# A change to a kernel

A Trainium2 kernel in raw Bass. Each change is traced through the code before it is run; then its result is given, and at the end why.

## The inputs

From the reference program:

~~~python
kernel_name = 'mk_lm_tower_d1_tok_ids2048_r4_fe0bb3'
~~~

The reference program's inputs, by name, type and shape:

~~~text
x: int32 [2, 1024]
L0_tok_hot_token_ids: int32 [8000]
L0_tok_hot_emb_w: float32 [8000, 512]
L0_tok_cold_emb_w: float32 [24000, 128]
L0_tok_proj_w: float32 [512, 128]
L0_attn_w_project: float32 [1536, 512]
L0_attn_w_out: float32 [512, 512]
L0_ffn_Wr: float32 [16, 512]
L0_ffn_bias: float32 [16]
L0_ffn_Wg: float32 [16, 512, 256]
L0_ffn_Wu: float32 [16, 512, 256]
L0_ffn_Wd: float32 [16, 256, 512]
L0_ffn_sWg: float32 [512, 256]
L0_ffn_sWu: float32 [512, 256]
L0_ffn_sWd: float32 [256, 512]
~~~

## The kernel

This version passes the check below. Parts that the changes do not touch are left out, as marked.

~~~python
from contextlib import ExitStack
import concourse.bass as bass
from concourse import mybir
F32 = mybir.dt.float32
F32R = mybir.dt.float32r
BF16 = mybir.dt.bfloat16
I32 = mybir.dt.int32
U32 = mybir.dt.uint32
ALU = mybir.AluOpType
ACT = mybir.ActivationFunctionType
AX = mybir.AxisListType
P = 128
VOCAB, NUM_HOT, NUM_COLD = 32000, 8000, 24000
BATCH, SEQ, D = 2, 1024, 512
T = BATCH * SEQ
NT = T // P
KC = D // P
LATENT = 128
HEADS, HD = 16, 32
GROUPS, GH = HEADS // 4, 4
ATT_SCALE = float(HD) ** -0.5
QT = SEQ // P
LN_EPS = 1e-5
E, TOPK, FF = 16, 2, 256
W_EPS = 1e-9
HI = VOCAB // 256
HOT_P, HOT_C = 125, 64
SKIP = 100000.0
TILES = TOPK * T // P + E - 1
WRING = 4
LAG = 4
SPLIT0 = 5
SLOT_RING = 6
SLOT0 = 6
FILL0 = NT // BATCH + 3
PSLOTS = 2
GATHER_AHEAD = 4
ZERO_PARTS = 4
class Chain:
    def __init__(self, eng, sem, start=0):
        self.eng, self.sem, self.n = eng, sem, start
    def __call__(self, ins):
        ins.then_inc(self.sem, 1)
        self.n = self.n + 1
        self.eng.wait_ge(self.sem, self.n)
def build(nc, a, out):
    ctx = ExitStack()
    with ctx:
        def sb(name, shape, dt=F32, where=ctx):
            return where.enter_context(nc.sbuf_tensor(name, shape, dt))
        def sem(name):
            return ctx.enter_context(nc.semaphore(name))
        ident = sb("ident", [P, P])
        ident_bf = sb("ident_bf", [P, P], BF16)
        tri_bf = sb("tri_bf", [P, P], BF16)
        ones_bf = sb("ones_bf", [P, P], BF16)
        mask_bf = sb("mask_bf", [P, P], BF16)
        iota_bf = sb("iota_bf", [P, 256], BF16)
        half_neg = sb("half_neg", [P, 1])
        iota_e = sb("iota_e", [P, E])
        iota_p128 = sb("iota_p128", [P, T // P])
        iota_j = sb("iota_j", [P, TILES])
        iota_f = sb("iota_f", [P, P])
        tok_no1 = sb("tok_no1", [P, NT])
        upto_e = sb("upto_e", [P, E, E])
        psum = ctx.enter_context(nc.psum_tensor("psum", [P, 8, 512], F32))
        def bank(i, n=1):
            return psum[:, i:i + n, :].rearrange("p a n -> p (a n)")
        xn2_dram = nc.dram_tensor("xn2_scratch", [T, D], F32, kind="Internal").ap()
        h_dram = nc.dram_tensor("h_scratch", [T, D], F32, kind="Internal").ap()
# ... lines 71 to 117 left out
        attnT = sb("attnT", [P, GROUPS * T])
# ... lines 119 to 124 left out
        q_stack, k_stack, v_unit = [], [], []
# ... lines 126 to 129 left out
        nmax = ak("nmax", [P, 4])
# ... lines 131 to 244 left out
        s_yadd = sem("y_added")
# ... lines 246 to 255 left out
        s_M = sem("row_max_ready")
# ... lines 257 to 301 left out
        BATCHES = 4
        PER = NT // BATCHES
        HEAD = 16
        STACKED = 16 * 8 * GH
        STEPS = QT * GH
        FILLS = 6
        def turned_banks(i):
            return 1 if i < 4 else 2
        def copier(i, h, k):
            return "dve" if k else "act"
        banks = [(i, h, k) for i in range(QT) for h in range(GH) for k in range(turned_banks(i))]
        UB = len(banks)
        UCOPY = {e: sum(copier(*x) == e for x in banks) for e in ("act", "dve")}
        def bank_no(i, h, k):
            return banks.index((i, h, k))
        def copies(e, upto):
            return sum(copier(*x) == e for x in banks[:upto])
        def wait_bank_free(pe, u, n):
            m = n - 2
            x = banks[m % UB]
            v = u if m >= 0 else u - 1
            e = copier(*x)
            pe.wait_ge(s_Ca if e == "act" else s_Cd, HEAD + v * UCOPY[e] + copies(e, m % UB + 1))
        def load_w(sp, g):
            sp.dma_start(w_unit[:, :, :], a["wqkv"][g] if isinstance(g, int) else
                         a["wqkv"][bass.ds(g, 1), :, :, :].rearrange("o p k n -> (o p) k n")).then_inc(s_w, 16)
        def stack(sp, u, b, sides=(0, 1), first=False):
            if not first:
                sp.wait_ge(s_S, HEAD + (u - 1) * STEPS)
            for side in sides:
                st = (q_stack, k_stack)[side][b]
                sp.wait_ge(s_lo, HEAD + 4 * u + 2 * side + 2)
                for r in range(4):
                    low = r % 2 if side == 0 else r // 2
                    src = part_lo if low else part_hi
                    for h in range(GH):
                        sp.dma_start(st[32 * r:32 * r + 32, h, :].bitcast(F32),
                                     src[32 * h:32 * h + 32, side, :].bitcast(F32)).then_inc(s_stack[b], 16)
        def att_sp(sp):
            def group(g, last):
                stack(sp, 2 * g + 1, 1)
                if not last:
                    sp.wait_ge(s_fill, HEAD + 2 * FILLS * (g + 1))
                    load_w(sp, g + 1)
                    stack(sp, 2 * g + 2, 0)
            with sp.Fori(0, GROUPS - 1) as g:
                group(g, False)
            group(GROUPS - 1, True)
        def passed(pool):
            pool.sem_inc(s_passed, 1)
        def split_part(pool, u, b, side, half, loaded):
            c = slice(half * 512, half * 512 + 512)
            pool.wait_ge(s_fact if side == 0 else s_fdve, HEAD + 3 * u + half + 1)
            if loaded is not None:
                pool.wait_ge(s_stack[1 - b], loaded)
            passed(pool)
            pool.tensor_copy(part_hi[:, side, c], full[:, side, :]).then_inc(s_hi, 1)
            pool.wait_ge(s_hi, HEAD + 4 * u + 2 * side + half + 1)
            pool.tensor_tensor(part_lo[:, side, c], full[:, side, :],
                               part_hi[:, side, c].bitcast(F32), ALU.subtract).then_inc(s_lo, 1)
        def att_pool(pool):
            def split(u, b, loaded):
                for side in range(2):
                    for half in range(2):
                        split_part(pool, u, b, side, half, loaded)
            def group(g, last):
                split(2 * g + 1, 1, STACKED * (g + 1))
                if not last:
                    split(2 * g + 2, 0, STACKED * (g + 1))
            with pool.Fori(0, GROUPS - 1) as g:
                group(g, False)
            group(GROUPS - 1, True)
        def fill_evac(eng, who, u, f, b):
            src = bank(7)
            n = HEAD + FILLS * u + f + 1
            if f in (0, 1) and who == "act":
                eng.wait_ge(s_fill, n)
                eng.wait_ge(s_lo, HEAD + 4 * u + (f if f else -2))
                eng.activation(full[:, 0, :], src, ACT.Copy, scale=-ATT_SCALE).then_inc(s_fact, 1)
            if f in (2, 3) and who == "dve":
                eng.wait_ge(s_fill, n)
                eng.wait_ge(s_lo, HEAD + 4 * u + (3 if f == 3 else 0))
                eng.tensor_copy(full[:, 1, :], src).then_inc(s_fdve, 1)
            if f in (4, 5) and who == ("act", "dve")[f - 4]:
                eng.wait_ge(s_fill, n)
                eng.wait_ge(s_PV, HEAD + (u - 1) * QT)
                dst = v_unit[b][:, 4 * (f - 4):4 * (f - 4) + 4, :].rearrange("p a n -> p (a n)")
                if who == "act":
                    eng.copy(dst, src).then_inc(s_fact, 1)
                else:
                    eng.tensor_copy(dst, src).then_inc(s_fdve, 1)
        def fill_piece(pe, u, b, f, k, loads):
            if k == 0:
# ... lines 395 to 397 left out
            if f < 4:
                side, half = f // 2, f % 2
                t0 = b * SEQ + half * 512
                mm = pe.matmul(bank(7), w_unit[:, k, side * P:(side + 1) * P], xnT[:, k, t0:t0 + 512],
                               start=(k == 0), stop=(k == KC - 1), skip_group_check=True)
            else:
                t0 = b * SEQ + ((f - 4) * 4 + k) * P
                for c in range(KC):
                    mm = pe.matmul(bank(7)[:, k * P:(k + 1) * P], xnT[:, c, t0:t0 + P],
                                   w_unit[:, c, 2 * P:3 * P], start=(c == 0), stop=(c == KC - 1))
            if k == KC - 1:
                mm.then_inc(s_fill, 1)
        def att_pe(pe):
            def scores(u, b, n):
                i, h = n // GH, n % GH
                pe.wait_ge(s_E, HEAD + u * STEPS + n - 1)
                dst = bank(2 * (n % 2), 2)
                qs = q_stack[b][:, h, i * P:(i + 1) * P]
                for c0 in range(0, (i + 1) * P, 512):
                    c1 = min(max((i + 1) * P, c0 + 256), c0 + 512)
                    own = c0 <= i * P < c1
                    mm = pe.matmul(dst[:, c0:c1], qs, k_stack[b][:, h, c0:c1], start=True, stop=not own)
                    if own:
                        mm = pe.matmul(dst[:, i * P:(i + 1) * P], ident_bf[:, :], mask_bf[:, :], start=False,
                                       stop=True)
                mm.then_inc(s_S, 1)
            def turn(u, n):
                i, h = n // GH, n % GH
                pe.wait_ge(s_E, HEAD + u * STEPS + n + 1)
                for k in range(turned_banks(i)):
                    m = bank_no(i, h, k)
                    wait_bank_free(pe, u, m)
                    for j in range(4 * k, min(4 * k + 4, i + 1)):
                        mm = pe.transpose(bank(4 + m % 2)[:, (j - 4 * k) * P:(j - 4 * k + 1) * P],
                                          probs[n % PSLOTS][:, j * P:(j + 1) * P], ident[:, :])
                    mm.then_inc(s_T, 1)
            def heads(u, b, i):
                last = bank_no(i, GH - 1, turned_banks(i) - 1) + 1
                for e, s in (("act", s_Ca), ("dve", s_Cd)):
                    pe.wait_ge(s, HEAD + u * UCOPY[e] + copies(e, last))
                pe.wait_ge(s_AT, HEAD + u * QT + i)
                for j in range(i + 1):
                    for h in range(GH):
                        pe.matmul(bank(6)[32 * h:32 * h + 32, 0:P], v_unit[b][:, j, 32 * h:32 * h + 32],
                                  probsT[i % 2][:, h, j * P:(j + 1) * P], start=(j == 0), stop=(j == i))
                pe.wait_ge(s_Z, HEAD + u * QT + i + 1)
                pe.transpose(bank(6)[:, P:2 * P], z_inv[:, i % 2, :, :].rearrange("p h d -> p (h d)"),
                             ident[:, :]).then_inc(s_PV, 1)
            def unit(u, b, g, prev, nxt):
                for n in range(STEPS):
                    if n + 1 < STEPS:
                        scores(u, b, n + 1)
                    elif nxt:
                        first_scores(u + 1, 1 - b, g + b)
                    if n >= 1:
                        turn(u, n - 1)
                    elif prev:
                        turn(u - 1, STEPS - 1)
                    if nxt and 0 <= (n - 2) // 5 < FILLS and (n - 2) % 5 < KC:
                        fill_piece(pe, u + 1, 1 - b, (n - 2) // 5, (n - 2) % 5, 16 * (g + 1 + b))
                    if n % GH == 2:
                        if n > GH:
                            heads(u, b, n // GH - 1)
                        elif prev:
                            heads(u - 1, 1 - b, QT - 1)
            def first_scores(u, b, g):
                pe.wait_ge(s_stack[b], STACKED * (g + 1))
                pe.wait_ge(s_fact, HEAD + 3 * u + 3)
                pe.wait_ge(s_fdve, HEAD + 3 * u + 3)
                scores(u, b, 0)
            first_scores(0, 0, 0)
            unit(0, 0, 0, False, True)
            with pe.Fori(0, GROUPS - 1) as g:
                unit(2 * g + 1, 1, g, True, True)
                unit(2 * g + 2, 0, g + 1, True, True)
            last = 2 * GROUPS - 1
            unit(last, 1, GROUPS - 1, True, False)
            turn(last, STEPS - 1)
            heads(last, 1, QT - 1)
        def copy_turned(eng, who, u, n):
            i, h = n // GH, n % GH
            for k in range(turned_banks(i)):
                if copier(i, h, k) != who:
                    continue
                m = bank_no(i, h, k)
                eng.wait_ge(s_T, HEAD + u * UB + m + 1)
                eng.wait_ge(s_PV, HEAD + u * QT + i - 1)
                c0, c1 = 4 * k * P, min(4 * k + 4, i + 1) * P
                dst, src = probsT[i % 2][:, h, c0:c1], bank(4 + m % 2)[:, 0:c1 - c0]
                if who == "act":
                    eng.copy(dst, src).then_inc(s_Ca, 1)
                else:
                    eng.tensor_copy(dst, src).then_inc(s_Cd, 1)
        def att_act(act):
            def exp(u, n):
                i, h = n // GH, n % GH
                act.wait_ge(s_M, HEAD + u * STEPS + n + 1)
                if n >= 2:
                    j, k = (n - 2) // GH, (n - 2) % GH
                    act.wait_ge(s_T, HEAD + u * UB + bank_no(j, k, turned_banks(j) - 1) + 1)
                else:
                    act.wait_ge(s_T, HEAD + u * UB - (2 if n == 0 else 0))
                act.wait_ge(s_Z, HEAD + u * QT + i - 1)
                act.activation(probs[n % PSLOTS][:, 0:(i + 1) * P], bank(2 * (n % 2), 2)[:, 0:(i + 1) * P], ACT.Exp,
                               bias=nmax[:, n % 4:n % 4 + 1], scale=-1.0,
                               accum_out=z_sum[:, i % 2, h:h + 1]).then_inc(s_E, 1)
            def z_row(u, i):
                act.wait_ge(s_PV, HEAD + u * QT + i + 1)
                act.wait_ge(s_AT, HEAD + u * QT + i - 1)
                act.copy(z_rows[:, i % 2, :], bank(6)[:, P:2 * P]).then_inc(s_ZR, 1)
            def unit(u, b, prev, nxt):
                for n in range(STEPS):
                    if n >= 2:
                        copy_turned(act, "act", u, n - 2)
                    elif prev:
                        copy_turned(act, "act", u - 1, STEPS + n - 2)
                    exp(u, n)
                    if nxt and (n - 2) % 5 == 4 % 5 and 0 <= (n - 2) // 5 - 0 < FILLS:
                        fill_evac(act, "act", u + 1, (n - 2) // 5 - 0, 1 - b)
                    if n % GH == 3:
                        if n > GH:
                            z_row(u, n // GH - 1)
                        elif prev:
                            z_row(u - 1, QT - 1)
            unit(0, 0, False, True)
            with act.Fori(0, GROUPS - 1) as g:
                unit(2 * g + 1, 1, True, True)
                unit(2 * g + 2, 0, True, True)
            last = 2 * GROUPS - 1
            unit(last, 1, True, False)
            for n in (STEPS - 2, STEPS - 1):
                copy_turned(act, "act", last, n)
            z_row(last, QT - 1)
        def att_dve(dve):
            def row_max(u, n):
                i = n // GH
                dve.wait_ge(s_S, HEAD + u * STEPS + n + 1)
                dve.wait_ge(s_E, HEAD + u * STEPS + n - 3)
                dve.tensor_reduce(nmax[:, n % 4:n % 4 + 1], bank(2 * (n % 2), 2)[:, 0:(i + 1) * P], AX.X,
                                  ALU.min).then_inc(s_M, 1)
            def z_invert(u, i):
                dve.wait_ge(s_E, HEAD + u * STEPS + GH * i + GH)
                dve.wait_ge(s_PV, HEAD + u * QT + i - 1)
                dve.reciprocal(z_rec[:, i % 2, :], z_sum[:, i % 2, :]).then_inc(s_Zr, 1)
                dve.wait_ge(s_Zr, HEAD + u * QT + i + 1)
                dve.tensor_copy(z_inv[:, i % 2, :, :],
                                z_rec[:, i % 2, :].unsqueeze(2).to_broadcast([P, GH, HD])).then_inc(s_Z, 1)
            def normalize(u, b, i, g):
                dve.wait_ge(s_ZR, HEAD + u * QT + i + 1)
                dst = attnT[:, bass.ds(g * T + (b * SEQ + i * P), P)]
                dve.tensor_tensor(dst, bank(6)[:, 0:P], z_rows[:, i % 2, :], ALU.mult).then_inc(s_AT, 1)
            def unit(u, b, g, pg, nxt):
                for n in range(STEPS):
                    row_max(u, n)
                    if nxt and (n - 2) % 5 == 4 % 5 and 0 <= (n - 2) // 5 - 0 < FILLS:
                        fill_evac(dve, "dve", u + 1, (n - 2) // 5 - 0, 1 - b)
                    if n >= 2:
                        copy_turned(dve, "dve", u, n - 2)
                    elif pg is not None:
                        copy_turned(dve, "dve", u - 1, STEPS + n - 2)
                    if n % GH == 0:
                        if n:
                            z_invert(u, n // GH - 1)
                        elif pg is not None:
                            z_invert(u - 1, QT - 1)
                    if n % GH == 3:
                        if n > GH:
                            normalize(u, b, n // GH - 1, g)
                        elif pg is not None:
                            normalize(u - 1, 1 - b, QT - 1, pg)
            unit(0, 0, 0, None, True)
            with dve.Fori(0, GROUPS - 1) as g:
                unit(2 * g + 1, 1, g, g, True)
                unit(2 * g + 2, 0, g + 1, g, True)
            last = 2 * GROUPS - 1
            unit(last, 1, GROUPS - 1, GROUPS - 1, False)
            for n in (STEPS - 2, STEPS - 1):
                copy_turned(dve, "dve", last, n)
            z_invert(last, QT - 1)
            normalize(last, 1, QT - 1, GROUPS - 1)
        def inv_std(pool, c):
            pool.wait_ge(s_var, c + 1)
            if c >= 2:
                pool.wait_ge(s_xn, c - 1)
            pool.tensor_tensor(rstd[:, c % 2:c % 2 + 1], mv[:, c % 2, 1:2], half_neg[:, :],
                               ALU.pow).then_inc(s_rstd, 1)
        ATT_DONE = HEAD + 2 * GROUPS * QT
        LAST = TILES - 1
        SHARED = NT
        PLANNED = 5
        def attn_tile(c):
            return attnT[:, :].rearrange("p (g t) -> p g t", g=GROUPS)[:, :, c * P:(c + 1) * P]
        def moe_sp(sp):
            units = 2 * GROUPS
            sp.wait_ge(s_hst, 16 * NT)
            sp.wait_ge(s_fill, HEAD + FILLS * units)
            sp.wait_ge(s_stack[1], STACKED * GROUPS)
            sp.wait_ge(s_fact, HEAD + FILLS // 2 * units)
            sp.wait_ge(s_fdve, HEAD + FILLS // 2 * units)
            sp.wait_ge(s_S, HEAD + STEPS * (units - 1))
            sp.wait_ge(s_PV, HEAD + QT * (units - 1))
            sp.dma_start(wo[:, :, :], a["woT"]).then_inc(s_wo, 16)
            for c in range(NT):
# ... lines 601 to 611 left out
            def load(e, s):
                src_gu = a["wgu"][bass.ds(e, 1), :, :, :].rearrange("o p k n -> (o p) k n")
                src_dn = a["wd"][bass.ds(e, 1), :, :, :].rearrange("o p k n -> (o p) k n")
                sp.dma_start(w_gu[:, s, :, :], src_gu).then_inc(s_wl[s], 16)
                sp.dma_start(w_dn[:, s, :, :], src_dn).then_inc(s_wl[s], 16)
            def ready(m, s):
                sp.wait_ge(s_wl[s], 32 * (m + 1))
                sp.sem_inc(s_wr, 1)
            def store(c):
                sp.wait_ge(s_acc, c + 1)
                sp.dma_start(out[c * P:(c + 1) * P, :], acc[:, c, :]).then_inc(s_out, 16)
# ... lines 623 to 632 left out
            with sp.Fori(1, E // WRING) as m:
                for s in range(WRING):
# ... lines 635 to 638 left out
                    ready(m, s)
            sp.wait_ge(s_yadd, 16 * TILES)
        def moe_pool(pool):
            pool.wait_ge(s_wo, 16)
# ... lines 643 to 647 left out
            def split_weights(c):
                w = (KC + 2) * D // NT
                part = lambda x: x.rearrange("p k n -> p (k n)")[:, c * w:(c + 1) * w]
                if c == 0:
                    pool.wait_ge(s_sw, 32)
                pool.tensor_copy(part(ws_hi[:, :, :]), part(ws_full[:, 0:KC + 2, :])).then_inc(s_wshi, 1)
                pool.wait_ge(s_wshi, c + 1)
                pool.tensor_tensor(part(ws_lo[:, :, :]), part(ws_full[:, 0:KC + 2, :]),
                                   part(ws_hi[:, :, :]).bitcast(F32), ALU.subtract).then_inc(s_wslo, 1)
            def split_rows(c):
                s = c % 2
                src = xnT[:, :, c * P:(c + 1) * P]
                pool.wait_ge(s_x2C, c + 1)
                if c >= 2:
                    pool.wait_ge(s_gu, c - 1)
                hi = xs_hi[:, s, :].rearrange("p (k n) -> p k n", k=KC)
                lo = xs_lo[:, s, :].rearrange("p (k n) -> p k n", k=KC)
                pool.tensor_copy(hi, src).then_inc(s_xshi, 1)
                pool.wait_ge(s_xshi, c + 1)
                pool.tensor_tensor(lo, src, hi.bitcast(F32), ALU.subtract).then_inc(s_xslo, 1)
# ... lines 668 to 683 left out
            def gather(j):
                s = j % 2
                if j >= 2:
                    pool.wait_ge(s_xT2, j - 1)
                    pool.wait_ge(s_xg[s], 16 * (j // 2))
                    passed(pool)
                pool.indirect_dma_start(
                    out=x_rows[s][:, :], out_offset=None, in_=xn2_dram,
                    in_offset=bass.IndirectOffsetOnAxis(ap=slot_tok[:, j:j + 1], axis=0),
                    bounds_check=T - 1, oob_is_err=False).then_inc(s_xg[s], 16)
            def add(j):
                pool.wait_ge(s_yc, j + 1)
                if j >= 1:
                    pool.wait_ge(s_yadd, 16 * j)
                passed(pool)
                pool.indirect_dma_start(
                    out=out, out_offset=bass.IndirectOffsetOnAxis(ap=slot_out[:, j:j + 1], axis=0),
                    in_=y_sb[:, j % 2, :], in_offset=None, bounds_check=T + P - 1, oob_is_err=True,
                    compute_op=ALU.add).then_inc(s_yadd, 16)
            for j in range(GATHER_AHEAD):
                gather(j)
            pool.wait_ge(s_out, 16 * NT)
            pool.wait_ge(s_pad, 16)
            passed(pool)
            for j in range(TILES):
                add(j)
                if j + GATHER_AHEAD < TILES:
                    gather(j + GATHER_AHEAD)
        def moe_act(act):
            def router_exp(q):
                r = slice(q * (NT // 2), (q + 1) * (NT // 2))
                act.wait_ge(s_shift, q + 1)
                act.activation(probs_e[:, r, :], logits[:, r, :], ACT.Exp).then_inc(s_exp, 1)
            def attention_high(c):
                if c >= 2:
                    act.wait_ge(s_op, c - 1)
                act.copy(at_hi[:, c % 2, :].rearrange("p (g n) -> p g n", g=GROUPS),
                         attn_tile(c)).then_inc(s_athi, 1)
# ... lines 722 to 733 left out
            def silu(n, p):
                act.wait_ge(s_gu, n + 1)
                if not isinstance(n, int) or n >= 2:
                    act.wait_ge(s_gated, n - 1)
                act.activation(silu_g[:, p, :], bank(2 + p)[:, 0:FF], ACT.Silu).then_inc(s_silu, 1)
            def turn_copy(n, p):
                act.wait_ge(s_gT, n + 1)
                if not isinstance(n, int) or n >= 2:
                    act.wait_ge(s_y, n - 1)
                act.copy(gated_T[:, p, :], bank(4 + p)[:, 0:FF]).then_inc(s_gC, 1)
            def turn_high(n):
                act.wait_ge(s_gT, n + 1)
                if n >= 2:
                    act.wait_ge(s_y, n - 1)
                act.copy(gs_hi[:, n % 2, :], bank(4 + n % 2)[:, 0:FF]).then_inc(s_gshi, 1)
# ... lines 749 to 752 left out
            def routed(m, s, first, added):
                n = SHARED + 2 * m + s
                q = 1 - s
                if first:
                    turn_high(n - 1)
                else:
                    turn_copy(n - 1, q)
                silu(n, s)
                if not first:
                    y_scale(n - 1, q, added)
            def y_scale(n, q, added):
                act.wait_ge(s_y, n + 1)
                if added is not None:
                    act.wait_ge(s_yadd, added)
                act.activation(y_sb[:, q, :], bank(6 + q), ACT.Copy,
                               scale=slot_w[:, bass.ds(n - SHARED, 1)]).then_inc(s_yc, 1)
            routed(0, 0, True, None)
            routed(0, 1, False, None)
# ... lines 771 to 778 left out
        def moe_dve(dve):
            step = Chain(dve, s_dve2)
            def residual(c):
                s = c % 2
                dve.wait_ge(s_op, c + 1)
                dve.wait_ge(s_hl[c], 16)
                step(dve.tensor_tensor(acc[:, c, :], acc[:, c, :], bank(s), ALU.add))
                step(dve.bn_stats(stats2[:, s, :], acc[:, c, :]))
                step(dve.bn_aggr(mv2[:, s, :], stats2[:, s, :]))
                dve.tensor_scalar(mv2[:, s, 1:2], mv2[:, s, 1:2], LN_EPS, None, ALU.add).then_inc(s_var2, 1)
            def norm2(c):
                s = c % 2
                dve.wait_ge(s_rstd2, c + 1)
                if c >= 2:
                    dve.wait_ge(s_x2T, c - 1)
                    dve.wait_ge(s_xst[s], 16 * (c // 2))
                dve.tensor_scalar(xn2[:, s, :], acc[:, c, :], mv2[:, s, 0:1], rstd2[:, s:s + 1],
                                  ALU.subtract, ALU.mult).then_inc(s_xn2, 1)
            def logit(c):
                dve.wait_ge(s_lg, c + 1)
                if c == 0:
                    dve.wait_ge(s_rtw, 32)
                dve.tensor_tensor(logits[:, c, :], bank(4 + c % 2)[:, 0:E], bias[:, :], ALU.add).then_inc(s_lgc, 1)
            def over_e(x, tiles=NT):
                return x.unsqueeze(2).to_broadcast([P, tiles, E])
            def half_tiles(q):
                return slice(q * (NT // 2), (q + 1) * (NT // 2))
            def router_shift(q):
                r = half_tiles(q)
                dve.wait_ge(s_lgc, (q + 1) * (NT // 2))
                step(dve.tensor_reduce(row_red[:, r], logits[:, r, :], AX.X, ALU.max))
                dve.tensor_tensor(logits[:, r, :], logits[:, r, :], over_e(row_red[:, r], NT // 2),
                                  ALU.subtract).then_inc(s_shift, 1)
            def router_probs(q):
                r = half_tiles(q)
                dve.wait_ge(s_exp, q + 1)
                step(dve.tensor_reduce(row_red[:, r], probs_e[:, r, :], AX.X, ALU.add))
                step(dve.reciprocal(row_red[:, r], row_red[:, r]))
                step(dve.tensor_tensor(probs_e[:, r, :], probs_e[:, r, :], over_e(row_red[:, r], NT // 2), ALU.mult))
            def top2(c0, c1):
                for c in range(c0, c1):
                    step(dve.max(top_v[:, c, :], probs_e[:, c, :]))
                    step(dve.max_index(top_i[:, c, :], top_v[:, c, :], probs_e[:, c, :]))
            def attention_low(c):
                dve.wait_ge(s_athi, c + 1)
                if c == 0:
                    dve.wait_ge(s_AT, ATT_DONE)
                if c >= 2:
                    dve.wait_ge(s_op, c - 1)
                four = [x[:, c % 2, :].rearrange("p (g n) -> p g n", g=GROUPS) for x in (at_lo, at_hi)]
                dve.tensor_tensor(four[0], attn_tile(c), four[1].bitcast(F32), ALU.subtract).then_inc(s_atlo, 1)
# ... lines 830 to 845 left out
            def weights():
                step(dve.tensor_tensor(w_sum[:, :], top_v[:, :, 0], top_v[:, :, 1], ALU.add))
                step(dve.tensor_scalar(w_sum[:, :], w_sum[:, :], W_EPS, None, ALU.add))
                step(dve.reciprocal(w_sum[:, :], w_sum[:, :]))
                step(dve.tensor_tensor(w_top[:, :, :], top_v[:, :, 0:TOPK],
                                       w_sum[:, :].unsqueeze(2).to_broadcast([P, NT, TOPK]), ALU.mult))
                step(dve.tensor_copy(top_f[:, :, :], top_i[:, :, 0:TOPK]))
                for k in range(TOPK):
                    step(dve.tensor_tensor(oh_e[:, k, :, :], iota_e[:, :].unsqueeze(1).to_broadcast([P, NT, E]),
                                           over_e(top_f[:, :, k]), ALU.is_equal))
                dve.tensor_tensor(oh_any[:, :, :], oh_e[:, 0, :, :], oh_e[:, 1, :, :], ALU.add).then_inc(s_oh, 1)
            def places():
                dve.wait_ge(s_rank, 1)
# ... lines 859 to 870 left out
            def choice_places():
                rank = bank(0)[:, 0:NT * E].rearrange("p (c e) -> p c e", e=E)
                step(dve.tensor_tensor(pos_all[:, :, :], rank, base_e[:, :].unsqueeze(1).to_broadcast([P, NT, E]),
                                       ALU.add))
                for k in range(TOPK):
                    step(dve.tensor_tensor(pos_pick[:, :, :], oh_e[:, k, :, :], pos_all[:, :, :], ALU.mult))
                    step(dve.tensor_reduce(pos_f[:, k, :], pos_pick[:, :, :], AX.X, ALU.add))
                step(dve.tensor_copy(pos_i[:, :, :], pos_f[:, :, :]))
                step(dve.tensor_scalar(pos_hl[:, 0, :, :], pos_i[:, :, :], 7, None, ALU.arith_shift_right))
                step(dve.tensor_scalar(pos_hl[:, 1, :, :], pos_i[:, :, :], P - 1, None, ALU.bitwise_and))
                step(dve.tensor_copy(pos_hlf[:, :, :, :], pos_hl[:, :, :, :]))
            def tile_experts():
                je = [P, TILES, E]
                step(dve.tensor_tensor(cmp_j[:, :, :], tiles_to[:, :].unsqueeze(1).to_broadcast(je),
                                       iota_j[:, :].unsqueeze(2).to_broadcast(je), ALU.is_le))
                step(dve.tensor_reduce(tile_e[:, :], cmp_j[:, :, :], AX.X, ALU.add))
                dve.tensor_scalar(tile_e_i[:, :], tile_e[:, :], float(E - 1), None, ALU.min).then_inc(s_plan, 1)
            def slot_onehots(n0, n1):
                for n in range(n0, n1):
                    c, k, r = n // TOPK, n % TOPK, n % SLOT_RING
                    if n >= SLOT_RING:
                        dve.wait_ge(s_slotm, n - SLOT_RING + 1)
                    dve.tensor_scalar(slot_lo[:, r, :], iota_f[:, :], pos_hlf[:, 1, k, c:c + 1], None,
                                      ALU.is_equal).then_inc(s_slot, 1)
                    dve.tensor_scalar(slot_hi[:, r, 0, :], iota_j[:, :], pos_hlf[:, 0, k, c:c + 1],
                                      tok_no1[:, c:c + 1], ALU.is_equal, ALU.mult).then_inc(s_slot, 1)
                    dve.tensor_scalar(slot_hi[:, r, 1, :], iota_j[:, :], pos_hlf[:, 0, k, c:c + 1],
                                      w_top[:, c, k:k + 1], ALU.is_equal, ALU.mult).then_inc(s_slot, 1)
            def slot_tokens():
                dve.wait_ge(s_slotm, TOPK * NT)
                dve.tensor_copy(slot_w[:, :], bank(1)[:, TILES:2 * TILES]).then_inc(s_plan, 1)
                step(dve.tensor_scalar(slot_f[:, :], bank(1)[:, 0:TILES], -1.0, None, ALU.add))
                dve.tensor_scalar(slot_tok[:, :], slot_f[:, :], 0.0, None, ALU.max).then_inc(s_plan, 1)
                step(dve.tensor_scalar(pad_row[:, :], tok_no1[:, 0:1], float(T), None, ALU.add))
                step(dve.tensor_scalar(slot_pad[:, :], slot_f[:, :], 0.0, pad_row[:, :], ALU.is_lt, ALU.mult))
                dve.tensor_tensor(slot_out[:, :], slot_pad[:, :], slot_f[:, :], ALU.add).then_inc(s_plan, 1)
            def gate(n, p):
                dve.wait_ge(s_silu, n + 1)
                if not isinstance(n, int) or n >= 2:
                    dve.wait_ge(s_gT, n - 1)
                dve.tensor_tensor(gated[:, p, :], silu_g[:, p, :], bank(2 + p)[:, FF:2 * FF],
                                  ALU.mult).then_inc(s_gated, 1)
            def turn_low(n):
                dve.wait_ge(s_gshi, n + 1)
                dve.tensor_tensor(gs_lo[:, n % 2, :], bank(4 + n % 2)[:, 0:FF], gs_hi[:, n % 2, :].bitcast(F32),
                                  ALU.subtract).then_inc(s_gC, 1)
            def shared_add(c):
                dve.wait_ge(s_y, c + 1)
                dve.tensor_tensor(acc[:, c, :], acc[:, c, :], bank(6 + c % 2), ALU.add).then_inc(s_acc, 1)
            router_shift(1)
            dve.wait_ge(s_moec, 7)
# ... lines 922 to 944 left out
            def row_copy(m, s, first):
                dve.wait_ge(s_xT2, 2 * m + (s + 1))
                if not first:
                    dve.wait_ge(s_gu, SHARED + 2 * m + (s - 1))
                dve.tensor_copy(x_T[:, s, :], bank(s)).then_inc(s_xC2, 1)
# ... lines 950 to 1026 left out
            def slots(n0, n1):
                for n in range(n0, n1):
                    pe.wait_ge(s_slot, 3 * n + 3)
                    pe.matmul(bank(1)[:, 0:2 * TILES], slot_lo[:, n % SLOT_RING, :],
                              slot_hi[:, n % SLOT_RING, :, :].rearrange("p a n -> p (a n)"), start=(n == 0),
                              stop=(n == TOPK * NT - 1), skip_group_check=True).then_inc(s_slotm, 1)
            def gate_up(n, p, k0, k1, lhs, rhs):
                if k0 == 0 and (not isinstance(n, int) or n >= 2):
                    pe.wait_ge(s_gated, n - 1)
                for k in range(k0, k1):
                    mm = pe.matmul(bank(2 + p), lhs(k), rhs(k), start=(k == 0), stop=(k == KC - 1),
                                   skip_group_check=True)
                if k1 == KC:
                    mm.then_inc(s_gu, 1)
            def turn_gated(n, p):
                pe.wait_ge(s_gated, n + 1)
                if not isinstance(n, int) or n >= 2:
                    pe.wait_ge(s_gC, n - 1)
                for k in range(2):
                    mm = pe.transpose(bank(4 + p)[:, k * P:(k + 1) * P], gated[:, p, k * P:(k + 1) * P], ident[:, :])
                mm.then_inc(s_gT, 1)
            def shared_down(n):
                p = n % 2
                pe.wait_ge(s_gC, n + 1)
                if n >= 2:
                    pe.wait_ge(s_acc, n - 1)
                for k in range(2):
                    for t, (g, w) in enumerate(((gs_hi, ws_hi), (gs_lo, ws_hi), (gs_hi, ws_lo))):
                        mm = pe.matmul(bank(6 + p), g[:, p, k * P:(k + 1) * P], w[:, KC + k, :],
                                       start=(k == 0 and t == 0), stop=(k == 1 and t == 2))
                mm.then_inc(s_y, 1)
# ... lines 1058 to 1068 left out
            def turn_rows(m, s, first):
                pe.wait_ge(s_xg[s], 16 * (m + 1))
                if not first:
                    pe.wait_ge(s_xC2, 2 * m + (s - 1))
                for k in range(KC):
                    mm = pe.transpose(bank(s)[:, k * P:(k + 1) * P], x_rows[s][:, k * P:(k + 1) * P], ident[:, :])
                mm.then_inc(s_xT2, 1)
# ... lines 1076 to 1093 left out
            def expert_half(j):
                e = pe.value_load(tile_e_i[0:1, bass.ds(j, 1)], min_val=0, max_val=E - 1)
                return pe.snap(e % WRING)
            def down_of(n, p, j, half):
                pe.wait_ge(s_gC, n + 1)
                if isinstance(j, int) and j < 2:
                    pe.wait_ge(s_acc, SHARED + j - 1)
                else:
                    pe.wait_ge(s_yc, j - 1)
                for k in range(2):
                    mm = pe.matmul(bank(6 + p), gated_T[:, p, k * P:(k + 1) * P],
                                   w_dn[:, bass.ds(half, 1), k, :].rearrange("p o n -> p (o n)"), start=(k == 0),
                                   stop=(k == 1))
                mm.then_inc(s_y, 1)
# ... lines 1108 to 1134 left out
                sp.wait_ge(s_h, c + 1)
                sp.dma_start(h_dram[c * P:(c + 1) * P, :], hot_vec[c][:, :]).then_inc(s_hst, 16)
                if c == NT - LAG:
                    stack(sp, 0, 0, (0,), first=True)
            stack(sp, 0, 0, (1,), first=True)
            att_sp(sp)
            moe_sp(sp)
        @block.gpsimd
        def _(pool):
            for s in (s_lo, s_hi):
                pool.sem_inc(s, HEAD)
            pool.memset(xn[:, 0, :], 0.0).then_inc(s_zeros, 1)
            for m, v in ((ident, 0.0), (ident_bf, 0.0), (tri_bf, 1.0), (mask_bf, 0.0)):
                pool.memset(m[:, :], v).then_inc(s_pool, 1)
            pool.memset(ones_bf[:, :], 1.0).then_inc(s_const, 1)
            pool.memset(half_neg[:, :], -0.5).then_inc(s_const, 1)
            pool.iota(iota_bf[:, :], pattern=[[1, 256]], base=0, channel_multiplier=0,
                      allow_small_or_imprecise_dtypes=True).then_inc(s_const, 1)
            pool.iota(row64[:, :], pattern=[[0, 1]], base=0, channel_multiplier=HOT_C,
                      allow_small_or_imprecise_dtypes=True).then_inc(s_const, 1)
            pool.iota(chunk1[:, :], pattern=[[1, HOT_C]], base=1, channel_multiplier=0,
                      allow_small_or_imprecise_dtypes=True).then_inc(s_const, 1)
            for m, pattern, base, rows in (
                    (iota_e, [[1, E]], 0, 0), (iota_p128, [[P, T // P]], 0, 0), (iota_j, [[1, TILES]], 0, 0),
                    (iota_f, [[1, P]], 0, 0), (tok_no1, [[P, NT]], 1, 1)):
                pool.iota(m[:, :], pattern=pattern, base=base, channel_multiplier=rows,
                          allow_small_or_imprecise_dtypes=True).then_inc(s_moec, 1)
            pool.memset(upto_e[:, :, :], 1.0).then_inc(s_moec, 1)
            pool.wait_ge(s_moec, 6)
            pool.affine_select(out=upto_e[:, :, :], in_=upto_e[:, :, :], compare_op=ALU.is_ge, fill=0.0, base=0,
                               pattern=[[1, E], [-1, E]], channel_multiplier=0).then_inc(s_moec, 1)
            pool.wait_ge(s_pool, 4)
            for m in (ident, ident_bf):
                pool.affine_select(out=m[:, :], in_=m[:, :], compare_op=ALU.not_equal, fill=1.0, base=0,
                                   pattern=[[-1, P]], channel_multiplier=1).then_inc(s_const, 1)
            pool.affine_select(out=tri_bf[:, :], in_=tri_bf[:, :], compare_op=ALU.is_gt, fill=0.0, base=0,
                               pattern=[[1, P]], channel_multiplier=-1).then_inc(s_const, 1)
            pool.affine_select(out=mask_bf[:, :], in_=mask_bf[:, :], compare_op=ALU.is_ge, fill=1e9, base=0,
                               pattern=[[-1, P]], channel_multiplier=1).then_inc(s_const, 1)
            pool.wait_ge(s_zero, 16 * (ZERO_PARTS + 1))
            for c in range(NT):
                pool.wait_ge(s_rows, c // PER + 1)
                pool.indirect_dma_start(
                    out=cold_lat[c][:, :], out_offset=None, in_=a["cold_emb"],
                    in_offset=bass.IndirectOffsetOnAxis(ap=cold_row[:, c:c + 1], axis=0),
                    bounds_check=NUM_COLD - 1, oob_is_err=False).then_inc(s_coldg[c], 16)
                pool.indirect_dma_start(
                    out=hot_vec[c][:, :], out_offset=None, in_=a["hot_emb"],
                    in_offset=bass.IndirectOffsetOnAxis(ap=hot_row[:, c:c + 1], axis=0),
                    bounds_check=NUM_HOT - 1, oob_is_err=False).then_inc(s_hotg[c], 16)
                if c >= LAG + 1:
# ... lines 1186 to 1194 left out
        def _(act):
# ... lines 1196 to 1198 left out
            for c in range(HOT_C):
                act.wait_ge(s_ohhi, c + 1)
                act.activation(oh_hi_row[:, c, :], oh_hi[:, c, :], ACT.Copy, scale=row64[:, :]).then_inc(s_row, 1)
                if c % 2:
                    act.wait_ge(s_ohlo, c + 1)
                    act.activation(oh_lo[:, c, 1, :], oh_lo[:, c, 0, :], ACT.Copy,
                                   scale=chunk1[:, c:c + 1]).then_inc(s_chunk_act, 1)
            for k in range(2):
                act.wait_ge(s_tohT, k + 1)
# ... lines 1208 to 1225 left out
        def _(dve):
# ... lines 1227 to 1231 left out
            def split_ids(raw, f, wrap, ints, hi, lo, clamp):
                step(dve.tensor_copy(f[:, :], raw[:, :]))
                step(dve.tensor_scalar(wrap[:, :], f[:, :], 0.0, float(VOCAB), ALU.is_lt, ALU.mult))
                step(dve.tensor_tensor(f[:, :], f[:, :], wrap[:, :], ALU.add))
                if clamp:
                    step(dve.tensor_scalar(f[:, :], f[:, :], 0.0, float(VOCAB - 1), ALU.max, ALU.min))
                step(dve.tensor_copy(ints[:, 0, :], f[:, :]))
                step(dve.tensor_scalar(ints[:, 1, :], ints[:, 0, :], 255, None, ALU.bitwise_and))
                step(dve.tensor_copy(lo[:, :], ints[:, 1, :]))
                step(dve.tensor_scalar(ints[:, 0, :], ints[:, 0, :], 8, None, ALU.arith_shift_right))
                step(dve.tensor_copy(hi[:, :], ints[:, 0, :]))
# ... lines 1243 to 1272 left out
            def look_up(c):
                s = c % 2
                if c >= 2:
                    dve.wait_ge(s_looked, 2 * (c - 1))
                dve.wait_ge(s_look, c + 1)
                for part, test, total in ((0, ALU.is_le, below), (1, ALU.is_equal, hot_no)):
                    dve.scalar_tensor_tensor(out=prod[:, s, part, :], in0=iota_bf[:, :], scalar=tok_lo[:, c:c + 1],
                                             in1=bank(4 + s)[:, 256 * part:256 * part + 256], op0=test,
                                             op1=ALU.mult, accum_out=total[:, c:c + 1]).then_inc(s_looked, 1)
            def row_numbers(k):
                r = slice(k * PER, (k + 1) * PER)
                dve.wait_ge(s_looked, 2 * (k + 1) * PER)
                step(dve.tensor_scalar(tmp_a[:, r], hot_no[:, r], 0.0, SKIP, ALU.is_equal, ALU.mult))
                step(dve.tensor_tensor(tmp_a[:, r], tmp_a[:, r], hot_no[:, r], ALU.add))
                dve.tensor_scalar(hot_row[:, r], tmp_a[:, r], -1.0, None, ALU.add).then_inc(s_dve, 1)
                step.n += 1
                step(dve.tensor_tensor(tmp_b[:, r], tok_f[:, r], below[:, r], ALU.subtract))
                step(dve.tensor_scalar(tmp_b[:, r], tmp_b[:, r], 0.0, float(NUM_COLD - 1), ALU.max, ALU.min))
                step(dve.tensor_scalar(tmp_a[:, r], hot_no[:, r], 0.0, SKIP, ALU.is_gt, ALU.mult))
                dve.tensor_tensor(cold_row[:, r], tmp_a[:, r], tmp_b[:, r], ALU.add).then_inc(s_rows, 1)
            def embed(c):
                s = c % 2
                dve.wait_ge(s_cvec, c + 1)
                dve.wait_ge(s_hotg[c], 16)
                hv = hot_vec[c]
                dve.tensor_tensor(hv[:, :], hv[:, :], bank(5 if s else 1), ALU.add).then_inc(s_h, 1)
                dve.wait_ge(s_h, c + 1)
                step(dve.bn_stats(stats[:, s, :], hv[:, :]))
                step(dve.bn_aggr(mv[:, s, :], stats[:, s, :]))
                dve.tensor_scalar(mv[:, s, 1:2], mv[:, s, 1:2], LN_EPS, None, ALU.add).then_inc(s_var, 1)
            def norm(c):
                s = c % 2
                dve.wait_ge(s_rstd, c + 1)
                if c >= 2:
                    dve.wait_ge(s_xT, c - 1)
                dve.tensor_scalar(xn[:, s, :], hot_vec[c][:, :], mv[:, s, 0:1], rstd[:, s:s + 1],
                                  ALU.subtract, ALU.mult).then_inc(s_xn, 1)
# ... lines 1310 to 1323 left out
        def _(pe):
# ... lines 1325 to 1357 left out
            for c in range(NT + 3):
                if c < NT:
# ... lines 1360 to 1362 left out
                    pe.transpose(bank(6 if c % 2 else 0)[:, 0:P], cold_lat[c][:, :],
                                 ident[:, :]).then_inc(s_coldT, 1)
                if 1 <= c <= NT:
                    t = c - 1
# ... lines 1367 to 1392 left out
    def gate_up(wg, wu):
        return c(np.concatenate([wg, wu], -1).reshape(-1, KC, P, D).transpose(0, 2, 1, 3))
    def down(wd):
        return c(wd.reshape(-1, FF // P, P, D).transpose(0, 2, 1, 3))
# ... lines 1397 to 1412 left out
def kernel(**inputs):
# ... lines 1414 to 1418 left out
    for name, x in layouts({k: np.asarray(v) for k, v in inputs.items()}).items():
        arrays[f"in_{name}"] = x
        aps[name] = nc.dram_tensor(f"in_{name}", x.shape, mybir.dt.from_np(x.dtype), kind="ExternalInput").ap()
    out = nc.dram_tensor("out_0", (T + P, D), F32, kind="ExternalOutput").ap()
# ... lines 1423 to 1426 left out
~~~

## The check

Each version is built for the chip and then run in the instruction-level simulator with its race detector on. The run must end, and the outputs must be finite and agree with the reference within bounds. A version can fail by a data race, a semaphore race, a deadlock, NaN or inf, wrong values, a read of memory that it has not written, or a refusal by the build. The simulator fills memory that was never written with NaN and refuses most reads of bytes that still belong to an earlier tile.

## Change 1, to the kernel above

~~~diff
--- before.py
+++ after.py
@@ -694,7 +694,7 @@
             def add(j):
                 pool.wait_ge(s_yc, j + 1)
                 if j >= 1:
-                    pool.wait_ge(s_yadd, 16 * j)
+                    pool.wait_ge(s_yadd, 16 * (j - 1))
                 passed(pool)
                 pool.indirect_dma_start(
                     out=out, out_offset=bass.IndirectOffsetOnAxis(ap=slot_out[:, j:j + 1], axis=0),
~~~

### Trace

1. The diff has one hunk, in `add(j)` of `moe_pool`: for `j >= 1` the wait on `s_yadd` falls from `16 * j` to `16 * (j - 1)`. The semaphore is `s_yadd`; the buffers touched by the DMA it guards are `out` (DRAM, accumulated rows), `y_sb[:, j % 2, :]` and `slot_out[:, j:j + 1]`. No shape, bank or tag changes.

2. Wait values by hand. Constants: T = 2048, `TILES = TOPK * T // P + E - 1` = 32 + 15 = 47. Before: add(1) waits 16, add(2) waits 32, add(46) waits 736. After: add(1) waits 0 (satisfied at once), add(2) waits 16, add(46) waits 720. So up to two accumulating DMAs, j-1 and j, may be in flight.

3. Does another wait hold add(j) behind add(j-1)? The other wait is `pool.wait_ge(s_yc, j + 1)`. `s_yc` comes from `y_scale` on the scalar engine, which waits `s_y` and, if `added is not None`, `s_yadd` at `added`. The printed calls are `routed(0, 0, True, None)` and `routed(0, 1, False, None)`; `routed(m, s, ...)` scales tile 2m+s-1, so the second call scales tile 0 with no such wait. The later calls are left out. The slot `y_sb[:, q, :]` has two copies, so tile j needs only add(j-2) finished for reuse, a count of 16 * (j - 1). Whether the hidden values ask for more cannot be read; two slots would serve no overlap of scaling with adding if they asked for 16 * j.

4. Between add(j-1) and add(j) the Pool loop also runs `gather(j + GATHER_AHEAD - 1)`, which is j+3. It waits `s_xT2 >= j + 2` and `s_xg[s]` at `16 * ((j+3) // 2)`. For j = 1, gather(4) waits `s_xT2 >= 3` and `s_xg[0] >= 32`, both about gathers and transposes. None of this counts `s_yadd`. Does the transpose of row tile 2 imply add(0) done? `turn_rows` waits `s_xg` and `s_xC2`; `row_copy` waits `s_xT2` and `s_gu`. These chains precede the down projection, not the add. For j = 44 and later no gather runs at all.

5. Do add(j-1) and add(j) touch the same bytes? Tile j holds the tokens routed to one expert; each token takes two distinct experts, so one token appears in two tiles. `slot_out` for a filled slot is the token number, so `out` rows recur in different tiles. For consecutive tiles of one expert rows are distinct, but where tile j-1 is the last of expert e and tile j the first of expert e+1, a token that chose both may sit in both. With 2048 tokens over 16 experts such pairs are expected: about 128 tiles-worth of slots each, and a pair of adjacent experts has on the order of 17 tokens under even routing. Padding is the surer overlap: `pad_row` is `tok_no1[:, 0:1] + T`, one padding row per partition, so two tiles padded at the same partition add into the same row from T up. Those rows are in the `T + P` tensor too.

6. Is concurrent accumulation ordered by being on one queue? The Trainium skill states that an accumulating DMA reads its destination and writes it later, nothing holding the bytes in between, and that another accumulate's write landing in between is lost even from the same ring; the semaphore of the earlier DMA must be awaited. It also says two DMAs on one engine or queue are unordered. So Pool issue order does not close it.

7. Semaphore side: could increments from two DMAs in flight fill one wait? With add(0) and add(1) both outstanding, add(2) waits `s_yadd >= 16`; each DMA posts sixteen +1 steps on its engines, so 16 may be a mixture. The Trainium skill warns that two in-flight DMAs sharing one semaphore make such a wait pass early. Thus the wait at 16 does not certify add(0), and any `y_scale` reuse wait of `s_yadd` may likewise be met by a mixture. This is an additional fault, reached at add(2), or at the hidden `added` wait for y_sb slot 0.

8. End: `sp.wait_ge(s_yadd, 16 * TILES)` waits 752, the total of all adds, so completion is intact and no wait rises; a deadlock is not introduced. Values and allocations are unchanged, so no build refusal follows.

9. Ranking. Add(1) issues without ordering against add(0) on the indirect `out` destination: the race is met first when add(1) is issued, if the two share a row. The mixed semaphore count is met at the following wait, where a semaphore race may be called instead if the two adds share no row. Wrong sums would be a later consequence. The forecast is a data race on `out`, with the semaphore race as the nearest rival.

Verdict before the run: it fails with a data race (chance of passing: 7 in 100).

### Result

The version failed with a data race.

~~~text
RaceCondition: Single-core race (core 0)
READ(out_0) without proper synchronization with prior op WRITE(out_0) that updates y_added to 16, but this READ only waited on y_added >= 0. Both are SDMA packets (numbered per (queue, engine) ring, over the whole run, in the order their producers registered them): prior is packet #36 on SWDGE queue 0 (qPoolDynamic) engine 0; current is packet #38 on SWDGE queue 0 (qPoolDynamic) engine 2: different SDMA engines of one queue, and nothing but a waited semaphore orders packets across engines. Remedy: wait the earlier DMA's semaphore before issuing the later one, or keep every packet of one destin [cut]
Prior Instruction I-1080 :  PL DMACopy out=[dt.float32@out_0_set:[[512, 2176], [1, 512]]] in=[dt.float32@y_sb_set:[[1024, 128], [1, 512]], dt.int32@slot_out_set:[[47, 128], [1, 1]], R[Pool_val_2175_1078]] queue=qPoolDynamic mode=Copy oob_is_err=True cce_op=AluOpType.add single_packet=False ant_dge_precooked=False  update:S[y_added]+=16
Current Instruction I-1092 :  PL DMACopy out=[dt.float32@out_0_set:[[512, 2176], [1, 512]]] in=[dt.float32@y_sb_set+512:[[1024, 128], [1, 512]], dt.int32@slot_out_set+1:[[47, 128], [1, 1]], R[Pool_val_2175_1090]] queue=qPoolDynamic mode=Copy oob_is_err=True cce_op=AluOpType.add single_packet=False ant_dge_precooked=False  update:S[y_added]+=16
~~~

## Why change 1 failed

Another version passed the same check. Against the failing version (the hunks that bear on the fault; 11 others are left out):

~~~diff
--- before.py
+++ after.py
@@ -694,7 +692,7 @@
             def add(j):
                 pool.wait_ge(s_yc, j + 1)
                 if j >= 1:
-                    pool.wait_ge(s_yadd, 16 * (j - 1))
+                    pool.wait_ge(s_yadd, 16 * j)
                 passed(pool)
                 pool.indirect_dma_start(
                     out=out, out_offset=bass.IndirectOffsetOnAxis(ap=slot_out[:, j:j + 1], axis=0),
~~~

In `add(j)` the change lowers `pool.wait_ge(s_yadd, 16 * j)` to `16 * (j - 1)`. For j = 1 this is 0, matching the message: "only waited on y_added >= 0". The two DMAs are add(0), I-1080, reading `y_sb_set` and `slot_out_set`, and add(1), I-1092, reading `y_sb_set+512` and `slot_out_set+1`. Both use `compute_op=ALU.add` into `out`, declared as 2176 = T + P rows. Add(1) therefore reads the destination while add(0) may still be writing it. Both sit on `qPoolDynamic`, but the packets are on engines 0 and 2, and the message says only a waited semaphore orders packets across engines.

The hunk shown restores `16 * j`, so each add issues only when all earlier adds have landed. That is a cure.

The deciding rule is on the Trainium skill's DMA page, and the message agrees that only a waited semaphore orders packets across engines: an accumulating DMA reads its destination and writes it later, and a write landing in between is lost even from the same ring, so the earlier semaphore must be waited on. A chip can be harmed wherever adjacent tiles share a row: a token that chose both experts at an expert boundary can lose an addend. Which row the first pair shares is not shown; the message prints the whole of `out` as the destination of both. Lost sums are not run.

The trace in hindsight. The forecast was right, and by the true cause. Step 6, with the value 0 found in step 2, decided it.

Step 2 is false in "up to two accumulating DMAs, j-1 and j": a wait of 16 at add(2) can be met by partial counts of add(0) and add(1), so three can overlap, as step 7 implies. Step 5 is false in "about 128 tiles-worth of slots each": 2 * 2048 / 16 = 256 slots, or 2 tiles, per expert under even routing; its 17 tokens (2048 / 120) stands.

Step 3's remark on the hidden `added` values was a guess; the message shows that nothing unseen orders the first pair. Step 7's mixed count is real by the skill page but not run; the passing version lacks it, because `16 * j` leaves one add in flight.

To carry over. When a wait before an accumulating indirect DMA is relaxed by one transfer, check whether the destination is shared by consecutive transfers, not only whether the source slot is double-buffered; one queue does not order them, and partial counts of two can meet the relaxed wait.
